# A change to a kernel

A Trainium2 kernel in Tile for eight cores. Each change is traced through the code before it is run; then its result is given, and at the end why.

## The inputs

From the reference program:

~~~python
kernel_name = 'mk_flamingo_gated_d2_seqx_r4_914268'
~~~

The reference program's inputs, by name, type and shape, before any split over the cores:

~~~text
x: bfloat16 [8, 512, 256]
ctx_1024: bfloat16 [8, 1601, 256]
g_xattn: bfloat16 [2]
g_ffn: bfloat16 [2]
L0_xattn_Wv: bfloat16 [256, 256]
L0_xattn_Wk: bfloat16 [256, 256]
L0_xattn_Wq: bfloat16 [256, 256]
L0_xattn_Wo: bfloat16 [256, 256]
L0_xattn_bo: bfloat16 [256]
L0_ffn_Wr: bfloat16 [256, 4]
L0_ffn_br: bfloat16 [4]
L0_ffn_We1: bfloat16 [4, 256, 1024]
L0_ffn_be1: bfloat16 [4, 1024]
L0_ffn_We2: bfloat16 [4, 1024, 256]
L0_ffn_be2: bfloat16 [4, 256]
L1_xattn_Q_weight: bfloat16 [256, 256]
L1_xattn_K_weight: bfloat16 [256, 256]
L1_xattn_V_weight: bfloat16 [256, 256]
L1_xattn_Q_A: bfloat16 [16, 256]
L1_xattn_Q_B: bfloat16 [256, 16]
L1_xattn_K_A: bfloat16 [16, 256]
L1_xattn_K_B: bfloat16 [256, 16]
L1_xattn_V_A: bfloat16 [16, 256]
L1_xattn_V_B: bfloat16 [256, 16]
L1_xattn_O_weight: bfloat16 [256, 256]
L1_ffn_gamma: bfloat16 [256]
L1_ffn_beta: bfloat16 [256]
L1_ffn_w_q: bfloat16 [2048, 256]
L1_ffn_keys: bfloat16 [8, 64, 2, 128]
L1_ffn_key_in: bfloat16 [4096, 256]
L1_ffn_key_out: bfloat16 [4096, 256]
~~~

## The kernel

This version passes the check below. Parts that the changes do not touch are left out, as marked.

~~~python
from contextlib import ExitStack
import ml_dtypes
import numpy as np
import concourse.bass as bass
import concourse.tile as tile
from concourse import mybir
from concourse.kernels.custom_comms.mesh import tile_mesh_allgather_device
F32 = mybir.dt.float32
BF = mybir.dt.bfloat16
I32 = mybir.dt.int32
ALU = mybir.AluOpType
ACTF = mybir.ActivationFunctionType
AX = mybir.AxisListType
P = 128
S = 512
D = 256
NK = 1601
KT = 13
KLAST = NK - 12 * P
H = 16
NB = 4
LN_EPS = 1e-5
GROUPS = [list(range(8))]
SAFE = 60.0
SLOT_NS = 1000
CH = [(0, 512), (512, 512), (1024, 512), (1536, NK - 1536)]
def input_shard_spec():
    ax = ("core_a", "core_b", "hbm")
    return {"x": (ax, None, None), "ctx_1024": (ax, None, None)}
def kernel(tc, ins, outs):
    nc = tc.nc
    V, A, G, T = nc.vector, nc.scalar, nc.gpsimd, nc.tensor
    out = outs[0]
    def kn(kt):
        return P if kt < 12 else KLAST
    def inline(arr, name):
        return nc.inline_tensor(arr, name=name)[:, :]
    with ExitStack() as top:
        const = top.enter_context(tc.sbuf_pool(name="const", bufs=1))
        small = top.enter_context(tc.sbuf_pool(name="small", bufs=4))
        def ctile(shape, dt, name, pool=const):
            return pool.tile(shape, dt, name=name, tag=name)
# ... lines 43 to 54 left out
        G.memset(neghalf[:], -0.5)
        zz = ctile([P, P], BF, "zz")
        G.memset(zz[:], 0.0)
        idx64 = ctile([P, 1, 64], I32, "idx64")
        iohi = ctile([P, P, 2], BF, "iohi")
        with ExitStack() as ph1:
            w1 = ph1.enter_context(tc.sbuf_pool(name="w1", bufs=1))
            st0 = ph1.enter_context(tc.sbuf_pool(name="st0", bufs=1))
            def load_w(key, eng, pool=w1):
                t = ctile([P, 2, D], BF, "raw_" + key, pool)
                eng.dma_start(out=t[:], in_=ins[key][:, :].rearrange("(c p) d -> p c d", p=P))
                return t
            ctx = ctile([P, KT, D], BF, "ctx", st0)
            wk = load_w("L0_xattn_Wk", nc.scalar, st0)
            for k0 in (0, 4, 8):
                nc.sync.dma_start(out=ctx[:, k0 : k0 + 4, :], in_=ins["ctx_1024"][0, k0 * P : (k0 + 4) * P, :].rearrange("(t p) d -> p t d", p=P))
            wq = load_w("L0_xattn_Wq", nc.scalar, st0)
            nc.sync.dma_start(out=ctx[0:KLAST, 12, :], in_=ins["ctx_1024"][0, 12 * P : NK, :])
# ... lines 73 to 102 left out
            nc.sync.dma_start(out=iota4[:], in_=inline(np.tile(np.arange(4, dtype=np.float32), (P, 1)), "c_iota4"))
# ... lines 104 to 146 left out
            def stats(src, mv):
                st = small.tile([P, 6], F32, name="ln_st", tag="ln_st")
                V.bn_stats(out=st[:], in_=src)
                V.bn_aggr(out=mv, in_=st[:])
            def rstd(mv, n):
                ve = small.tile([P, n], F32, name="ln_ve", tag=f"ln_ve{n}")
                V.tensor_scalar(out=ve[:].unsqueeze(2), in0=mv, scalar1=LN_EPS, scalar2=None, op0=ALU.add)
                rs = small.tile([P, n], F32, name="ln_rs", tag=f"ln_rs{n}")
                G.tensor_tensor(out=rs[:], in0=ve[:], in1=neghalf[:, 0:n], op=ALU.pow)
                return rs
            def layernorm(src, dst):
                mv = small.tile([P, 1, 2], F32, name="ln_mv", tag="ln_mv")
                stats(src, mv[:, 0, :])
                rs = rstd(mv[:, :, 1:2], 1)
                V.tensor_scalar(out=dst, in0=src, scalar1=mv[:, 0, 0:1], scalar2=rs[:], op0=ALU.subtract, op1=ALU.mult)
            def tview(tp):
                return tp.rearrange("p (dc oc) q -> p dc (oc q)", oc=2)
            big = ph1.enter_context(tc.sbuf_pool(name="big", bufs=2))
            ps_s = ph1.enter_context(tc.psum_pool(name="ps_s", bufs=2))
            ps_a = ph1.enter_context(tc.psum_pool(name="ps_a", bufs=1))
            ps_m = ph1.enter_context(tc.psum_pool(name="ps_m", bufs=3))
            order = ExitStack()
            order.enter_context(tc.manual_schedule(engines={mybir.EngineType.PE, mybir.EngineType.Activation}))
            def mm_ps():
                return ps_m.tile([P, 512], F32, name="mm", tag="mm")
            def tr_ps():
                return ps_m.tile([P, 8, P], BF, name="mmt", tag="mm")
            def sc_ps():
                return ps_s.tile([P, 2, 512], F32, name="sc", tag="sc")
            def acopy(out, in_):
                A.copy(out=out, in_=in_)
            def vcopy(out, in_):
                V.tensor_copy(out=out, in_=in_)
            def transpose_to(dst, src):
                tp = tr_ps()
                for c in range(2):
                    T.transpose(out=tp[:, c, :], in_=src[:, c * P : (c + 1) * P], identity=ident[:])
                V.tensor_copy(out=dst, in_=tp[:, 0:2, :])
            def wtrans(src):
                tp = tr_ps()
                for dc in range(2):
                    for oc in range(2):
                        T.transpose(out=tp[:, dc * 2 + oc, :], in_=src[:, oc, dc * P : (dc + 1) * P], identity=ident[:])
                return tp[:, 0:4, :]
            def padded(dst, tp, copy):
                for dc in range(2):
                    copy(out=dst[:, dc, :, 0:16], in_=tp[:, 2 * dc : 2 * dc + 2, :].rearrange("p o (h j) -> p (o h) j", j=16))
            xn4 = st0.tile([P, 4, D], BF, name="xn4")
            layernorm(x_sb[:, 0, :], xn4[:, 0, :])
            for k0 in range(0, KT, 4):
                G.memset(vv[:, k0 : min(k0 + 4, KT), :, 16:32], 0.0)
                G.memset(vv[:, k0 : min(k0 + 4, KT), :, 16:17], 1.0)
            G.iota(idx64[:], pattern=[[0, 1], [1, 64]], base=0, channel_multiplier=0)
            G.iota(iohi[:], pattern=[[1, P], [0, 2]], base=0, channel_multiplier=0, allow_small_or_imprecise_dtypes=True)
            def warm(n):
                wt = mm_ps()
                for _ in range(n):
                    T.matmul(out=wt[:], lhsT=zz[:], rhs=zz[:].unsqueeze(1).to_broadcast([P, 4, P]), start=True, stop=True)
            warm(13)
            def ctx_t(ci, copy):
                tp = tr_ps()
                for i, kt in enumerate(range(4 * ci, min(4 * ci + 4, KT))):
                    for c in range(2):
                        T.transpose(out=tp[:, c * 4 + i, 0 : kn(kt)], in_=ctx[0 : kn(kt), kt, c * P : (c + 1) * P], identity=ident[0 : kn(kt), 0 : kn(kt)])
                c0, n = CH[ci]
                copy(ctxT[:, :, c0 : c0 + n], tp.rearrange("p (c i) q -> p c (i q)", c=2)[:, :, 0:n])
            def k_mm(o, Gi, ci):
                c0, n = CH[ci]
                for c in range(2):
                    T.matmul(out=o, lhsT=wkT[:, c, 4 * Gi : 4 * Gi + 4, :].rearrange("p g j -> p (g j)"), rhs=ctxT[:, c, c0 : c0 + n], start=c == 0, stop=c == 1)
            def k_ev_v(out, in_):
                V.tensor_scalar(out=out, in0=in_, scalar1=aug[:], scalar2=None, op0=ALU.add)
            def k_ev_a(out, in_):
                A.activation(out=out, in_=in_, func=ACTF.Identity, bias=aug[:])
            qbd = {}
            def build_qbd(b):
                if b not in qbd:
                    qbd[b] = big.tile([P, 4, 256], BF, name="qbd", tag="qbd", bufs=2)
                for g in range(2):
                    V.tensor_scalar(out=qbd[b][:, :, g * P : (g + 1) * P], in0=qT[:, :, b * P : (b + 1) * P], scalar1=pmask[:, g : g + 1], scalar2=None, op0=ALU.mult)
# ... lines 227 to 236 left out
            for Gi in range(4):
                pk = mm_ps() if Gi < 2 else sc_ps()[:, 0, :]
                k_mm(pk[:, 0:512] if Gi < 2 else pk, Gi, 0)
                (k_ev_v if Gi % 2 else k_ev_a)(kT[:, Gi, 0:512], pk[:, 0:512] if Gi < 2 else pk)
            def q_rest(part):
                if part == 0:
                    mv3 = small.tile([P, 3, 2], F32, name="mv3", tag="mv3", bufs=1)
# ... lines 244 to 248 left out
                elif part == 1:
# ... lines 250 to 253 left out
                    vcopy(xnT[:].rearrange("p c (t q) -> p c t q", q=P)[:, :, 1:4, :], tq[:].rearrange("p (c t) q -> p c t q", c=2)[:, :, 1:4, :])
                else:
                    for Gi in (0, 1) if part == 2 else (2, 3):
                        pq = mm_ps()
                        for c in range(2):
# ... lines 259 to 262 left out
            flag = ctile([1, 1], I32, "flag", w1)
            def v_mm(k0):
                pv = mm_ps()
                k1 = min(k0 + 2, KT)
                for kt in range(k0, k1):
                    for c in range(2):
                        T.matmul(out=pv[0 : kn(kt), 256 * (kt - k0) : 256 * (kt - k0) + 256], lhsT=ctxT[:, c, kt * P : kt * P + kn(kt)], rhs=wvT[:, c, :], start=c == 0, stop=c == 1)
                n = kn(k1 - 1)
                A.copy(out=vv[0:n, k0:k1, :, 0:16], in_=pv[0:n, 0 : 256 * (k1 - k0)].rearrange("p (k h j) -> p k h j", h=H, j=16))
            def k_pair(ci, pr):
                for k in range(2):
                    pk = mm_ps()
                    k_mm(pk[:], 2 * pr + k, ci)
                    c0, n = CH[ci]
                    k_ev_v(kT[:, 2 * pr + k, c0 : c0 + n], pk[:])
            def k_last():
                pk = mm_ps()
                c0, n = CH[3]
                for Gi in range(4):
                    k_mm(pk[:, 128 * Gi : 128 * Gi + n], Gi, 3)
                k_ev_v(kT[:, :, c0 : c0 + n], pk.rearrange("p (g q) -> p g q", g=4)[:, :, 0:n])
            def k_absmax(ci):
                c0, n = CH[ci]
                V.tensor_reduce(out=kc[:, :, ci], in_=kT[:, :, c0 : c0 + n], axis=AX.X, op=ALU.max, apply_absolute_value=True)
            def guard_flag():
                V.tensor_reduce(out=kq[:, 0, :], in_=kc[:], axis=AX.X, op=ALU.max)
                pr4 = ctile([P, 4], F32, "pr4", w1)
                V.tensor_tensor(out=pr4[:], in0=kq[:, 0, :], in1=kq[:, 1, :], op=ALU.mult)
                pr16 = ctile([P, 4, 4], F32, "pr16", w1)
                V.tensor_tensor(out=pr16[:], in0=pr4[:].unsqueeze(2).to_broadcast([P, 4, 4]), in1=gmask[:].unsqueeze(1).to_broadcast([P, 4, 4]), op=ALU.mult)
                return pr16
            def guard_flag2(pr16):
                pg = mm_ps()
                T.matmul(out=pg[0:1, 0:16], lhsT=onesf[:], rhs=pr16[:].rearrange("p a b -> p (a b)"), start=True, stop=True)
                bmax = ctile([1, 1], F32, "bmax", w1)
                V.tensor_reduce(out=bmax[:], in_=pg[0:1, 0:16], axis=AX.X, op=ALU.max)
                V.tensor_scalar(out=flag[:], in0=bmax[:], scalar1=float(SAFE * 16.0), scalar2=None, op0=ALU.is_gt)
            def setup1():
# ... lines 301 to 331 left out
                v_mm(10)
                V.tensor_reduce(out=kq[:, 1, :], in_=qT[:], axis=AX.X, op=ALU.max, apply_absolute_value=True)
                pr16 = guard_flag()
                yield
# ... lines 336 to 339 left out
            def fallback(acc):
# ... lines 341 to 343 left out
                mx = small.tile([P, 256], F32, name="mx", tag="mx", bufs=1)
                mh = small.tile([P, 64], F32, name="mh", tag="mh", bufs=1)
                mz = st0.tile([P, 4, 4, 32], BF, name="mz", tag="mz", bufs=1)
                kg = big.tile([P, NK], BF, name="p1", tag="p1", bufs=1)
                qg = big.tile([P, P], BF, name="fq", tag="fq", bufs=1)
                V.memset(mz[:], 0.0)
                with tc.For_i(0, 4, 1) as Gi:
                    V.tensor_copy(out=kg[:], in_=kf[:, bass.ds(Gi * NK, NK)])
                    with tc.For_i(0, 4, 1) as t:
                        V.tensor_copy(out=qg[:], in_=qf[:, bass.ds(Gi * S + t * P, P)])
                        for g in range(4):
                            r = slice(32 * g, 32 * g + 17)
                            for ci, (c0, n) in enumerate(CH):
                                pm = mm_ps()
                                T.matmul(out=pm[:, 0:n], lhsT=qg[r, :], rhs=kg[r, c0 : c0 + n], start=True, stop=True, tile_position=(32 * g, 0))
                                V.tensor_reduce(out=mx[:, bass.ds(t * 64 + Gi * 16 + (g * 4 + ci), 1)], in_=pm[:, 0:n], axis=AX.X, op=ALU.max)
                V.tensor_reduce(out=mh[:], in_=mx[:].rearrange("p (h c) -> p h c", c=4), axis=AX.X, op=ALU.max, negate=True)
                for t in range(4):
                    V.tensor_copy(out=mz[:, :, :, 16], in_=mh[:, 16 * t : 16 * t + 16].rearrange("p (G g) -> p G g", g=4))
# ... lines 363 to 367 left out
                build_qbd(1)
                T.matmul(out=acc[:], lhsT=zz[:], rhs=zz[:].unsqueeze(1).to_broadcast([P, 4, P]), start=True, stop=False, skip_group_check=True)
                kg = big.tile([P, 4, P], BF, name="fk", tag="fk", bufs=1)
                vg = big.tile([P, H, 32], BF, name="fv", tag="fv", bufs=1)
                def tile_(kt, n, last):
# ... lines 373 to 376 left out
                    for u in range(2):
                        sc = sc_ps()
                        for j in range(2):
                            for k in range(2):
                                r = slice(64 * k, 64 * k + 64)
                                T.matmul(
                                    out=sc[0:n, k, 256 * j : 256 * j + 256], lhsT=kg[r, 2 * u + j, 0:n],
                                    rhs=qbd[0][r, 2 * u + j, :], start=True, stop=True, tile_position=(64 * k, 0),
                                )
                        pt = big.tile([P, 2, 2, 2, P], BF, name="pt", tag="pt", bufs=4)
                        A.activation(out=pt[0:n], in_=sc[0:n].rearrange("p k (j g q) -> p k j g q", g=2, q=P), func=ACTF.Exp, scale=1.0 / 16.0)
                        pts.append(pt)
                    for j in range(4):
                        for g in range(4):
                            T.matmul(
                                out=acc[32 * g : 32 * g + 32, j * P : (j + 1) * P],
                                lhsT=vg[0:n, 4 * j + g, :], rhs=pts[j // 2][0:n, g // 2, j % 2, g % 2, :],
                                start=False, stop=last, tile_position=(0, 32 * g), skip_group_check=True,
                            )
                with tc.For_i(0, 12, 1) as kt:
                    tile_(kt, P, False)
                tile_(12, KLAST, True)
            def setup2():
                tp = tr_ps()
# ... lines 401 to 425 left out
                for nm, raw in (("V", Vw), ("Q", Qw), ("K", Kw)):
# ... lines 427 to 429 left out
                    bT = w1.tile([16, 2, P], BF, name="bT" + nm)
# ... lines 431 to 434 left out
                    for c in range(2):
                        T.matmul(out=pe[:, c * D : (c + 1) * D], lhsT=bT[:, c, :], rhs=loraA[nm][:], start=True, stop=True)
                    V.tensor_tensor(out=e[:], in0=raw[:], in1=pe[:].rearrange("p (c d) -> p c d", c=2), op=ALU.add)
                    eff[nm] = e
# ... lines 439 to 446 left out
            def quad(t):
                sh = list(t.shape)
                if len(sh) == 4:
                    return t[:].rearrange("p c h j -> p (c h j)").rearrange("p (i d) -> p i d", d=D)
                return t[:].rearrange("p c s -> p (c s)").rearrange("p (i d) -> p i d", d=D)
            loads = []
            def prefetch3():
                spare = [big.tile([P, 4, D], BF, name=f"kin{i}", tag=f"kin{i}", bufs=1) for i in range(6)]
                bufs = [quad(wkT), quad(wqT), xn4[:], quad(xnT)] + [t[:] for t in spare]
                for i in range(12):
                    buf = bufs[i % len(bufs)]
                    if i < 8:
                        src = ins["L1_ffn_key_in"][:, :].rearrange("(p l) d -> p l d", l=32)[:, 4 * i : 4 * i + 4, :]
                    else:
                        src = ins["L1_ffn_w_q"][(i - 8) * 512 : (i - 7) * 512, :].rearrange("(b p) d -> p b d", p=P)
                    loads.append((buf, src))
                for buf, src in loads[: len(bufs)]:
                    nc.sync.dma_start(out=buf, in_=src)
# ... lines 465 to 468 left out
            def prefetch_out():
                src = ins["L1_ffn_key_out"][:, :].rearrange("(p l) d -> p l d", l=32)
                for i in range(4):
                    nc.sync.dma_start(out=ko[i // 2][:, 8 * (i % 2) : 8 * (i % 2) + 8, :], in_=src[:, 8 * i : 8 * i + 8, :])
            def setup3():
                n0 = 10
                for i in range(8):
                    tp = tr_ps()
                    kin = loads[i][0]
                    for c in range(2):
                        for k in range(4):
                            T.transpose(out=tp[:, c * 4 + k, :], in_=kin[:, k, c * P : (c + 1) * P], identity=ident[:])
                    (acopy if i % 2 else vcopy)(out=key_inT[:, :, 4 * i : 4 * i + 4, :], in_=tp.rearrange("p (c i) q -> p c i q", c=2))
                    if n0 + i < len(loads):
                        nc.sync.dma_start(out=loads[n0 + i][0], in_=loads[n0 + i][1])
# ... lines 484 to 491 left out
                for half in range(4):
                    wqp = loads[8 + half][0]
                    for dc in range(2):
                        pe = mm_ps()
                        for h in range(4):
                            T.matmul(out=pe[:, h * 64 : (h + 1) * 64], lhsT=wqp[:, h, dc * P : (dc + 1) * P], rhs=k4[:, 4 * (half % 2) + h, :, half // 2], start=True, stop=True)
                        A.copy(out=Wc[:, dc, half * 256 : (half + 1) * 256], in_=pe[:, 0:256])
                    yield 300
            M = {"pe": 0.0, "act": 0.0}
            ends = [0.0, 0.0]
            ready = {}
            lock = {"moe": False, "l1": False}
            def act_add(ns):
                M["act"] = max(M["act"], M["pe"]) + ns
                return M["act"]
            def rest(b, acc):
                oT = big.tile([P, 512], BF, name="oT", tag="oT")
# ... lines 509 to 514 left out
                rc = small.tile([P, H], F32, name="rc", tag="rc")
                V.reciprocal(out=rc[:], in_=t4[:, :, 16])
                at = big.tile([P, D], BF, name="at", tag="at")
                V.tensor_tensor(out=at[:].rearrange("p (h j) -> p h j", j=16), in0=t4[:, :, 0:16], in1=rc[:].unsqueeze(2).to_broadcast([P, H, 16]), op=ALU.mult)
                yield 260, 900
                aT = big.tile([P, 2, P], BF, name="aT", tag="aT")
                transpose_to(aT[:], at[:])
                yield 130, 450
                x1 = big.tile([P, D], F32, name="x1", tag="x1")
                x2 = big.tile([P, D], F32, name="x2", tag="x2")
                xT1 = big.tile([P, 2, P], BF, name="xT1", tag="xT1")
                xT2 = big.tile([P, 2, P], BF, name="xT2", tag="xT2")
# ... lines 527 to 530 left out
                xn = big.tile([P, D], BF, name="xn", tag="xn")
# ... lines 532 to 538 left out
                lg = small.tile([P, 8], F32, name="lg", tag="lg")
                G.memset(lg[:], -3.0e38)
                V.tensor_tensor(out=lg[:, 0:4], in0=pl[:, 0:4], in1=br[:], op=ALU.add)
                m8 = small.tile([P, 8], F32, name="m8", tag="m8")
                V.max(out=m8[:], in_=lg[:])
                i8 = small.tile([P, 8], mybir.dt.uint32, name="i8", tag="i8")
                V.max_index(out=i8[:], in_max=m8[:], in_values=lg[:])
                ixf = small.tile([P, 1], F32, name="ixf", tag="ixf")
                V.tensor_copy(out=ixf[:], in_=i8[:, 0:1])
                mk = big.tile([P, 4], F32, name="mk", tag="mk")
                V.tensor_scalar(out=mk[:], in0=iota4[:], scalar1=ixf[:], scalar2=th[:, 2:3], op0=ALU.is_equal, op1=ALU.mult)
                def up(e, hf, h1):
                    ph = mm_ps()
                    for f in range(4):
                        for c in range(2):
                            T.matmul(out=ph[:, f * P : (f + 1) * P], lhsT=We1[:, e, c, (hf * 4 + f) * P : (hf * 4 + f + 1) * P], rhs=xT1[:, c, :], start=c == 0, stop=c == 1)
                    k = e * 8 + hf * 4
                    V.tensor_tensor(
                        out=h1[:, hf * 4 : hf * 4 + 4, :], in0=ph[:].rearrange("p (f q) -> p f q", f=4),
                        in1=ncol[:, k : k + 4].unsqueeze(2).to_broadcast([P, 4, P]), op=ALU.max,
                    )
                def down(e, h1):
                    po = mm_ps()
                    for f in range(8):
                        T.matmul(out=po[:, 0:D], lhsT=h1[:, f, :], rhs=We2[:, e, f, :], start=f == 0, stop=False, skip_group_check=True)
                    for dc in range(2):
                        T.matmul(out=po[:, dc * P : (dc + 1) * P], lhsT=rsel[:, 2 * e + dc, :], rhs=cb[:], start=False, stop=True, skip_group_check=True)
                    V.scalar_tensor_tensor(out=x2[:], in0=po[:, 0:D], scalar=mk[:, e : e + 1], in1=(x1 if e == 0 else x2)[:], op0=ALU.mult, op1=ALU.add)
                while lock["moe"]:
                    yield 0, 300
                lock["moe"] = True
                prev = None
                for e in range(4):
                    h1 = big.tile([P, 8, P], BF, name="h1", tag="h1", bufs=3)
# ... lines 573 to 581 left out
                xn = big.tile([P, D], BF, name="xn", tag="xn")
# ... lines 583 to 587 left out
                tT = big.tile([P, 2, P], BF, name="tT", tag="tT")
# ... lines 589 to 593 left out
                yield 260, 600
                while lock["l1"]:
                    yield 0, 300
                lock["l1"] = True
                m4 = small.tile([P, 4], F32, name="m4", tag="m4")
                s1 = big.tile([P, NK], F32, name="s1", tag="s1", bufs=1)
                for ci, (c0, n) in enumerate(CH):
# ... lines 601 to 604 left out
                    if ci % 2:
                        yield 524, 0 if ci < 2 else 1700
                nm = small.tile([P, 1], F32, name="nm", tag="nm")
                V.tensor_reduce(out=nm[:], in_=m4[:], axis=AX.X, op=ALU.max, negate=True)
                yield 0, 300
                p1 = big.tile([P, NK], BF, name="p1", tag="p1", bufs=1)
                den = small.tile([P, 2], F32, name="den", tag="den")
                A.activation(out=p1[:, 0:1024], in_=s1[:, 0:1024], func=ACTF.Exp, bias=nm[:], accum_out=den[:, 0:1])
                e1 = act_add(1040)
                yield 0, 0 if final else 1000
                A.activation(out=p1[:, 1024:NK], in_=s1[:, 1024:NK], func=ACTF.Exp, bias=nm[:], accum_out=den[:, 1:2])
                rd = small.tile([P, 1], F32, name="rd", tag="rd")
# ... lines 617 to 621 left out
                p1T = big.tile([P, KT, P], BF, name="p1T", tag="p1T", bufs=1)
                for k0, k1 in ((0, 8), (8, 13)):
                    tp = tr_ps()
                    for kt in range(k0, k1):
                        T.transpose(out=tp[0 : kn(kt), kt - k0, :], in_=p1[:, kt * P : kt * P + kn(kt)], identity=ident[:])
                    if k1 == 8:
                        V.tensor_copy(out=p1T[:, 0:8, :], in_=tp[:])
                    else:
                        V.tensor_copy(out=p1T[:, 8:12, :], in_=tp[:, 0:4, :])
                        V.tensor_copy(out=p1T[0:KLAST, 12, :], in_=tp[0:KLAST, 4, :])
                    yield (530, max(0, e2 + 150 - M["pe"] - 530)) if k1 == 8 else (330, 600)
                pc = mm_ps()
                for dc in range(2):
                    for kt in range(KT):
                        T.matmul(out=pc[:, dc * P : (dc + 1) * P], lhsT=ctx[0 : kn(kt), kt, dc * P : (dc + 1) * P], rhs=p1T[0 : kn(kt), kt, :], start=kt == 0, stop=kt == KT - 1)
                pcT = big.tile([P, 2, P], BF, name="pcT", tag="pcT", bufs=1)
# ... lines 638 to 643 left out
                xn = big.tile([P, D], BF, name="xn", tag="xn")
                layernorm(x3[:, b, :], xn[:])
                lock["l1"] = False
                yield 260, 2500
                transpose_to(xT3[:, :, b * P : (b + 1) * P], xn[:])
# ... lines 649 to 652 left out
            def step(g):
                c = next(g, None)
                if c is None:
                    active.remove(g)
                    return 0
                cost, lat = c if isinstance(c, tuple) else (c, 400)
                M["pe"] += cost
                ready[g] = M["pe"] + lat
                return cost
            def pick(gens):
                for g in gens:
                    if ready.get(g, 0.0) <= M["pe"]:
                        return g
                return None
            def slot(budget=SLOT_NS):
                while budget > 0:
                    g = pick(active)
                    if g is None:
                        break
                    budget -= step(g)
            pend = []
            accs = {}
            def av(b, kt, pts):
                if kt == 0 and b not in accs:
                    accs[b] = ps_a.tile([P, 512], F32, name="acc", tag="acc")
# ... lines 678 to 680 left out
                for j in range(4):
                    for g in range(4):
                        T.matmul(
                            out=acc[32 * g : 32 * g + 32, j * P : (j + 1) * P],
                            lhsT=vv[0:n, kt, 4 * j + g, :], rhs=pts[j // 2][0:n, g // 2, j % 2, g % 2, :],
                            start=kt == 0 and j == 0, stop=kt == KT - 1, tile_position=(0, 32 * g), skip_group_check=True,
                        )
                if kt == KT - 1 and b > 0:
                    active.append(rest(b, acc))
                    step(active[-1])
            def scores(b, kt, u):
                n = kn(kt)
                M["pe"] = max(M["pe"], ends[-2] + 100) + 370
                ends.append(act_add(904))
                sc = sc_ps()
                for j in range(2):
                    for k in range(2):
                        r = slice(64 * k, 64 * k + 64)
                        T.matmul(
                            out=sc[0:n, k, 256 * j : 256 * j + 256], lhsT=kT[r, 2 * u + j, kt * P : kt * P + n],
                            rhs=qbd[b][r, 2 * u + j, :], start=True, stop=True, tile_position=(64 * k, 0),
                        )
                pt = big.tile([P, 2, 2, 2, P], BF, name="pt", tag="pt", bufs=4)
                A.activation(out=pt[0:n], in_=sc[0:n].rearrange("p k (j g q) -> p k j g q", g=2, q=P), func=ACTF.Exp, scale=1.0 / 16.0)
                return pt
            def hot(n):
                wt = sc_ps()
                for _ in range(n):
                    T.matmul(out=wt[:, 0, :], lhsT=zz[:], rhs=zz[:].unsqueeze(1).to_broadcast([P, 4, P]), start=True, stop=True)
            s1gen = setup1()
            dve = ExitStack()
            dve.enter_context(tc.manual_schedule(engines={mybir.EngineType.DVE}))
            fill = setup3()
            for b in range(NB):
                for kt in range(KT):
                    if b == 0 and kt == KT - 1:
                        for _ in s1gen:
                            pass
                        fv = nc.values_load(flag[0:1, 0:1], min_val=0, max_val=1)
                        tc.mark_branch_hint_location("fb", hint="LikelyTaken")
                        build_qbd(1)
                        dve.close()
                    elif kt == 6 and 1 <= b < NB - 1:
                        build_qbd(b + 1)
                    p0 = scores(b, kt, 0)
                    if b == 0:
                        next(s1gen, None)
                        if kt == 8:
                            active.append(setup2())
                        slot()
                    p1_ = scores(b, kt, 1)
                    if pend:
                        av(*pend.pop(0))
                    pend.append((b, kt, (p0, p1_)))
                    if b:
                        slot()
                if b == 0:
                    while pend:
                        av(*pend.pop(0))
                    with tc.If(fv != 0, label="fb"):
                        fallback(accs[0])
                    prefetch3()
                    active.append(rest(0, accs[0]))
                    step(active[-1])
            while pend:
                av(*pend.pop(0))
            prefetch_out()
            final.append(1)
            filling = True
            while active:
                g = pick(active)
                if g is not None:
                    step(g)
                    continue
                gap = min(ready[g] for g in active) - M["pe"]
                if filling and gap > 300:
                    c = next(fill, None)
                    filling = c is not None
                    M["pe"] += c or 0
                else:
                    if gap > 800:
                        hot(int(gap) // 400)
                    M["pe"] += gap
            order.close()
            for _ in fill:
                pass
        with ExitStack() as ph2:
            t1 = ph2.enter_context(tc.sbuf_pool(name="t1", bufs=1))
            tb = ph2.enter_context(tc.sbuf_pool(name="tb", bufs=2))
            ps_w = ph2.enter_context(tc.psum_pool(name="ps_w", bufs=3))
            ps_m = ph2.enter_context(tc.psum_pool(name="ps_m2", bufs=2))
            def two():
                return ps_w.tile([P, 2, 512], F32, name="two", tag="two")
            mine = t1.tile([P, 4], F32, name="mine")
            for c in range(2):
                V.bn_aggr(out=mine[:, 2 * c : 2 * c + 2], in_=bst[:, c].rearrange("p b s -> p (b s)"))
            sqm = t1.tile([P, 2], F32, name="sqm")
            mv2 = mine[:].rearrange("p (c s) -> p c s", s=2)
            V.tensor_tensor(out=sqm[:], in0=mv2[:, :, 0], in1=mv2[:, :, 0], op=ALU.mult)
            V.tensor_tensor(out=mv2[:, :, 1], in0=mv2[:, :, 1], in1=sqm[:], op=ALU.add)
            every = t1.tile([P, 8, 4], F32, name="every")
            tile_mesh_allgather_device(tc, every[:], mine[:], "R p f -> S p R f", replica_groups=GROUPS)
            tot = t1.tile([P, 2, 2], F32, name="tot")
            V.tensor_reduce(out=tot[:].rearrange("p c s -> p (c s)"), in_=every[:].rearrange("p r f -> p f r"), axis=AX.X, op=ALU.add)
            V.tensor_scalar(out=tot[:], in0=tot[:], scalar1=0.125, scalar2=None, op0=ALU.mult)
            var = t1.tile([P, 2], F32, name="var")
            V.tensor_tensor(out=var[:], in0=tot[:, :, 0], in1=tot[:, :, 0], op=ALU.mult)
            V.tensor_tensor(out=var[:], in0=tot[:, :, 1], in1=var[:], op=ALU.subtract)
            V.tensor_scalar(out=var[:], in0=var[:], scalar1=0.0, scalar2=1e-5, op0=ALU.max, op1=ALU.add)
            rst = t1.tile([P, 2], F32, name="rst")
            G.tensor_tensor(out=rst[:], in0=var[:], in1=neghalf[:, 0:2], op=ALU.pow)
            sc_a = t1.tile([P, 2], F32, name="sc_a")
            sc_b = t1.tile([P, 2], F32, name="sc_b")
            V.tensor_tensor(out=sc_a[:], in0=rst[:], in1=cols[:, 32:34], op=ALU.mult)
            V.tensor_tensor(out=sc_b[:], in0=tot[:, :, 0], in1=sc_a[:], op=ALU.mult)
            V.tensor_tensor(out=sc_b[:], in0=cols[:, 34:36], in1=sc_b[:], op=ALU.subtract)
            xbn = t1.tile([P, 2, S], BF, name="xbn")
            for c in range(2):
                V.tensor_scalar(out=xbn[:, c, :], in0=xT3[:, c, :], scalar1=sc_a[:, c : c + 1], scalar2=sc_b[:, c : c + 1], op0=ALU.mult, op1=ALU.add)
            ph2.enter_context(tc.manual_schedule(engines={mybir.EngineType.PE, mybir.EngineType.Activation, mybir.EngineType.DVE}))
            gl = t1.tile([P, 32, S], BF, name="gl")
            def gelu(i0, i1):
                for i in range(i0, i1):
                    po = two()
                    for k in range(2):
                        for c in range(2):
                            T.matmul(out=po[:, k, :], lhsT=key_inT[:, c, 2 * i + k, :], rhs=xT3[:, c, :], start=c == 0, stop=c == 1)
                    A.activation(out=gl[:, 2 * i : 2 * i + 2, :], in_=po[:], func=ACTF.Gelu)
            st = [dict() for _ in range(4)]
            def sims(t):
                sp = two()
                for n in range(2):
                    for c in range(2):
                        T.matmul(out=sp[:, n, :], lhsT=xbn[:, c, t * P : (t + 1) * P], rhs=Wc[:, c, n * 512 : (n + 1) * 512], start=c == 0, stop=c == 1)
                st[t]["sp"] = sp
            def top_a(t):
                sp = st[t]["sp"]
                emb = tb.tile([P, 16, 64], I32, name="emb", tag="emb", bufs=1)
                V.scalar_tensor_tensor(out=emb[:], in0=sp[:].bitcast(I32).rearrange("p a (b c) -> p (a b) c", c=64), scalar=-64, in1=idx64[:].to_broadcast([P, 16, 64]), op0=ALU.bitwise_and, op1=ALU.bitwise_or)
                tops = tb.tile([P, 16, 8], F32, name="tops", tag="tops")
                for i in range(16):
                    V.max(out=tops[:, i, :], in_=emb[:, i, :].bitcast(F32))
                ti = tb.tile([P, 2, 8, 8], I32, name="ti", tag="ti")
                tf = tops[:].rearrange("p (s h) a -> p s h a", s=2)
                tI = tops[:].bitcast(I32).rearrange("p (s h) a -> p s h a", s=2)
                V.tensor_scalar(out=ti[:, 0], in0=tI[:, 0], scalar1=63, scalar2=6, op0=ALU.bitwise_and, op1=ALU.logical_shift_left)
                V.tensor_scalar(out=ti[:, 1], in0=tI[:, 1], scalar1=63, scalar2=None, op0=ALU.bitwise_and)
                cs = tb.tile([P, 8, 28], F32, name="cs", tag="cs")
                ci = tb.tile([P, 8, 28], I32, name="ci", tag="ci")
                for (src, dst, op) in ((tf, cs, ALU.add), (ti, ci, ALU.bitwise_or)):
                    V.tensor_tensor(
                        out=dst[:, :, 0:16].rearrange("p h (a b) -> p h a b", b=8),
                        in0=src[:, 0, :, 0:2].unsqueeze(3).to_broadcast([P, 8, 2, 8]),
                        in1=src[:, 1].unsqueeze(2).to_broadcast([P, 8, 2, 8]), op=op,
                    )
                    V.tensor_tensor(
                        out=dst[:, :, 16:28].rearrange("p h (a b) -> p h a b", b=2),
                        in0=src[:, 0, :, 2:8].unsqueeze(3).to_broadcast([P, 8, 6, 2]),
                        in1=src[:, 1, :, 0:2].unsqueeze(2).to_broadcast([P, 8, 6, 2]), op=op,
                    )
                ce = tb.tile([P, 8, 28], I32, name="ce", tag="ce")
                V.scalar_tensor_tensor(out=ce[:].rearrange("p h a -> p (h a)"), in0=cs[:].bitcast(I32).rearrange("p h a -> p (h a)"), scalar=-4096, in1=ci[:].rearrange("p h a -> p (h a)"), op0=ALU.bitwise_and, op1=ALU.bitwise_or)
                t2 = tb.tile([P, 8, 8], F32, name="t2", tag="t2")
                for h in range(8):
                    V.max(out=t2[:, h, :], in_=ce[:, h, :].bitcast(F32))
                dd = tb.tile([P, 8, 8], F32, name="dd", tag="dd")
                V.tensor_tensor(out=dd[:], in0=t2[:], in1=t2[:, :, 0:1].to_broadcast([P, 8, 8]), op=ALU.subtract)
                ei = tb.tile([P, 2, 64], I32, name="ei", tag="ei")
                t2i = t2[:].bitcast(I32).rearrange("p h r -> p (h r)")
                V.tensor_scalar(out=ei[:, 0, :], in0=t2i, scalar1=5, scalar2=127, op0=ALU.logical_shift_right, op1=ALU.bitwise_and)
                V.tensor_scalar(out=ei[:, 1, :], in0=t2i, scalar1=31, scalar2=None, op0=ALU.bitwise_and)
                eb = tb.tile([P, 3, 64], BF, name="eb", tag="eb")
                V.tensor_copy(out=eb[:, 0:2, :], in_=ei[:])
                st[t].update(dd=dd, eb=eb)
            def exps(t):
                A.activation(out=st[t]["dd"][:], in_=st[t]["dd"][:], func=ACTF.Exp)
            def top_b(t):
                dd, eb = st[t]["dd"], st[t]["eb"]
                sm = tb.tile([P, 8], F32, name="sm", tag="sm")
                V.tensor_reduce(out=sm[:], in_=dd[:], axis=AX.X, op=ALU.add)
                V.reciprocal(out=sm[:], in_=sm[:])
                V.tensor_tensor(out=eb[:, 2, :].rearrange("p (h r) -> p h r", r=8), in0=dd[:], in1=sm[:].unsqueeze(2).to_broadcast([P, 8, 8]), op=ALU.mult)
            def top_c(t):
                tr(t, 2, 3)
                oj, w2 = st[t]["oj"], st[t]["eT"][:, 2, :].rearrange("p (g t) -> p g t", t=2)
                (V if t == 3 else G).tensor_tensor(out=oj[:], in0=oj[:], in1=w2.unsqueeze(2).to_broadcast([P, 32, 32, 2]), op=ALU.mult)
            def tr(t, j0, j1):
                if "eT" not in st[t]:
                    st[t]["eT"] = tb.tile([P, 3, 64], BF, name="eT", tag="eT")
                tp = ps_m.tile([P, 8, P], BF, name="mm2t", tag="mm2")
                for half in range(2):
                    r = slice(64 * half, 64 * half + 64)
                    for j in range(j0, j1):
                        T.transpose(out=tp[r, j, 0:64], in_=st[t]["eb"][r, j, :], identity=ident[r, r])
                V.tensor_copy(out=st[t]["eT"][:, j0:j1, :], in_=tp[:, j0:j1, 0:64])
            def onehot_j(t):
                oj = tb.tile([P, 32, 32, 2], BF, name="oj", tag="oj")
                lo2 = st[t]["eT"][:, 1, :].rearrange("p (g t) -> p g t", t=2)
                V.tensor_tensor(out=oj[:], in0=iohi[:, 0:32, :].unsqueeze(1).to_broadcast([P, 32, 32, 2]), in1=lo2.unsqueeze(2).to_broadcast([P, 32, 32, 2]), op=ALU.is_equal)
                st[t].update(oj=oj, cc=tb.tile([P, 32, P], BF, name="cc", tag="cc"), ws=[])
            def onehot_i(t, c0=0, c1=4):
                if c0 == 0:
                    st[t]["oi"] = tb.tile([P, 32, P, 2], BF, name="oi", tag="oi")
                oi = st[t]["oi"]
                hi2 = st[t]["eT"][:, 0, :].rearrange("p (g t) -> p g t", t=2)
                for g0 in range(8 * c0, 8 * c1, 8):
                    gs = slice(g0, g0 + 8)
                    V.tensor_tensor(out=oi[:, gs], in0=iohi[:].unsqueeze(1).to_broadcast([P, 8, P, 2]), in1=hi2[:, gs].unsqueeze(2).to_broadcast([P, 8, P, 2]), op=ALU.is_equal)
            def weights(t, keep=0):
                oi, oj = st[t]["oi"], st[t]["oj"]
                if keep:
                    st[t]["py"] = ps_m.tile([P, 512], F32, name="mm2", tag="mm2")
                for k in range(4):
                    wp = two()
                    for i in range(16):
                        tg, t2_ = (k * 16 + i) // 2, i % 2
                        for half in range(2):
                            r = slice(64 * half, 64 * half + 64)
                            T.matmul(out=wp[:, half, i * 32 : (i + 1) * 32], lhsT=oi[r, tg, :, t2_], rhs=oj[r, tg, :, t2_], start=True, stop=True, tile_position=(64 * half, 0))
                    for _ in range(keep + 3 if keep and k == 3 else keep):
                        T.matmul(out=st[t]["py"][:], lhsT=zz[:], rhs=zz[:].unsqueeze(1).to_broadcast([P, 4, P]), start=True, stop=True)
                    ws = tb.tile([P, 2, 32, 16], BF, name="ws", tag="ws", bufs=8)
                    A.copy(out=ws[:], in_=wp[:].rearrange("p s (t l) -> p s l t", l=32))
                    st[t]["ws"].append(ws)
            def mults(t):
                for k in range(4):
                    (G if k < (3, 3, 2, 0)[t] else V).tensor_tensor(
                        out=st[t]["cc"][:].rearrange("p l (s t) -> p s l t", s=2)[:, :, :, k * 16 : (k + 1) * 16],
                        in0=st[t]["ws"][k][:],
                        in1=gl[:, :, t * P : (t + 1) * P].rearrange("p l (s t) -> p s l t", s=2)[:, :, :, k * 16 : (k + 1) * 16],
                        op=ALU.mult,
                    )
            def project(t):
                py = st[t].get("py") or ps_m.tile([P, 512], F32, name="mm2", tag="mm2")
                for lo in range(32):
                    T.matmul(out=py[:, 0:D], lhsT=st[t]["cc"][:, lo, :], rhs=ko[lo // 16][:, lo % 16, :], start=lo == 0, stop=lo == 31)
                st[t]["py"] = py
            def store(t):
                outt = tb.tile([P, D], BF, name="outt", tag="outt")
                V.scalar_tensor_tensor(out=outt[:], in0=st[t]["py"][:, 0:D], scalar=th[:, 3:4], in1=x3[:, t, :], op0=ALU.mult, op1=ALU.add)
                allo = tb.tile([P, 8, D], BF, name="allo", tag="allo")
                tile_mesh_allgather_device(tc, allo[:], outt[:], "R p f -> S p R f", replica_groups=GROUPS)
                nc.sync.dma_start(out=out[:, t * P : (t + 1) * P, :].rearrange("r p d -> p r d"), in_=allo[:])
            gelu(0, 3)
            sims(0)
            sims(1)
            top_a(0)
            gelu(3, 9)
            tr(0, 0, 2)
            gelu(9, 16)
            top_a(1)
            onehot_j(0)
            onehot_i(0)
            tr(1, 0, 2)
            exps(0)
            exps(1)
            top_b(0)
            top_c(0)
            onehot_j(1)
            top_b(1)
            top_c(1)
            sims(2)
            weights(0)
            onehot_i(1)
            top_a(2)
            exps(2)
            tr(2, 0, 2)
            mults(0)
            weights(1)
            onehot_j(2)
            onehot_i(2)
            top_b(2)
            top_c(2)
            sims(3)
            project(0)
            top_a(3)
            exps(3)
            mults(1)
            tr(3, 0, 2)
            weights(2)
            project(1)
            store(0)
            onehot_j(3)
            top_b(3)
            onehot_i(3, 0, 2)
            top_c(3)
            onehot_i(3, 2, 4)
            mults(2)
            store(1)
            weights(3, keep=1)
            project(2)
            mults(3)
            project(3)
            store(2)
            store(3)
~~~

## The check

Each version is built for the chip and then run in the instruction-level simulator with its race detector on. The run must end, and the outputs must be finite and agree with the reference within bounds. A version can fail by a data race, a semaphore race, a deadlock, NaN or inf, wrong values, a read of memory that it has not written, or a refusal by the build. The simulator fills memory that was never written with NaN and refuses most reads of bytes that still belong to an earlier tile. Tile gives a tile its slot at its first write; tiles of one tag take their slots in the order in which the code first writes them, while other ready work may be reordered; a deadlock over slots is found when the kernel is built. The race detector takes semaphore waits and drains, with what follows from them, as order. Queue order serves between TensorE's matmuls and transposes, except in the row-tile case below; on another engine it does not order a compute instruction's write after an earlier compute instruction's read, whatever the distance. It also counts as data races, when nothing orders them, two engines on one PSUM bank and 32-partition quadrant, reads included; two matmuls from different row tiles of one tiling mode into one bank and quadrant; and two Pool instructions in which different Q7 cores both read or both write the same 16 partitions, the cores being counted from each operand's start partition. A wait on an engine's compute instruction covers its earlier compute instructions. Most reads of SBUF or PSUM bytes last written under another tensor's name are refused, padding included.

## Change 1, to the kernel above

~~~diff
--- before.py
+++ after.py
@@ -886,19 +886,15 @@
                 for g0 in range(8 * c0, 8 * c1, 8):
                     gs = slice(g0, g0 + 8)
                     V.tensor_tensor(out=oi[:, gs], in0=iohi[:].unsqueeze(1).to_broadcast([P, 8, P, 2]), in1=hi2[:, gs].unsqueeze(2).to_broadcast([P, 8, P, 2]), op=ALU.is_equal)
-            def weights(t, keep=0):
+            def weights(t, k0=0, k1=4):
                 oi, oj = st[t]["oi"], st[t]["oj"]
-                if keep:
-                    st[t]["py"] = ps_m.tile([P, 512], F32, name="mm2", tag="mm2")
-                for k in range(4):
+                for k in range(k0, k1):
                     wp = two()
                     for i in range(16):
                         tg, t2_ = (k * 16 + i) // 2, i % 2
                         for half in range(2):
                             r = slice(64 * half, 64 * half + 64)
                             T.matmul(out=wp[:, half, i * 32 : (i + 1) * 32], lhsT=oi[r, tg, :, t2_], rhs=oj[r, tg, :, t2_], start=True, stop=True, tile_position=(64 * half, 0))
-                    for _ in range(keep + 3 if keep and k == 3 else keep):
-                        T.matmul(out=st[t]["py"][:], lhsT=zz[:], rhs=zz[:].unsqueeze(1).to_broadcast([P, 4, P]), start=True, stop=True)
                     ws = tb.tile([P, 2, 32, 16], BF, name="ws", tag="ws", bufs=8)
                     A.copy(out=ws[:], in_=wp[:].rearrange("p s (t l) -> p s l t", l=32))
                     st[t]["ws"].append(ws)
@@ -910,9 +906,9 @@
                         in1=gl[:, :, t * P : (t + 1) * P].rearrange("p l (s t) -> p s l t", s=2)[:, :, :, k * 16 : (k + 1) * 16],
                         op=ALU.mult,
                     )
-            def project(t):
+            def project(t, l0=0, l1=32):
                 py = st[t].get("py") or ps_m.tile([P, 512], F32, name="mm2", tag="mm2")
-                for lo in range(32):
+                for lo in range(l0, l1):
                     T.matmul(out=py[:, 0:D], lhsT=st[t]["cc"][:, lo, :], rhs=ko[lo // 16][:, lo % 16, :], start=lo == 0, stop=lo == 31)
                 st[t]["py"] = py
             def store(t):
@@ -926,9 +922,9 @@
             sims(1)
             top_a(0)
             gelu(3, 9)
+            top_a(1)
             tr(0, 0, 2)
             gelu(9, 16)
-            top_a(1)
             onehot_j(0)
             onehot_i(0)
             tr(1, 0, 2)
@@ -946,30 +942,34 @@
             exps(2)
             tr(2, 0, 2)
             mults(0)
+            sims(3)
             weights(1)
             onehot_j(2)
             onehot_i(2)
             top_b(2)
+            project(0)
             top_c(2)
-            sims(3)
-            project(0)
+            mults(1)
+            store(0)
+            project(1)
             top_a(3)
+            weights(2)
             exps(3)
-            mults(1)
             tr(3, 0, 2)
-            weights(2)
-            project(1)
-            store(0)
+            store(1)
             onehot_j(3)
+            onehot_i(3, 0, 2)
             top_b(3)
-            onehot_i(3, 0, 2)
             top_c(3)
+            mults(2)
+            weights(3, 0, 2)
             onehot_i(3, 2, 4)
-            mults(2)
-            store(1)
-            weights(3, keep=1)
-            project(2)
+            project(2, 0, 8)
+            weights(3, 2, 3)
+            project(2, 8, 16)
+            weights(3, 3, 4)
+            project(2, 16, 32)
+            store(2)
             mults(3)
             project(3)
-            store(2)
             store(3)
~~~

### Trace

Step 1. The diff in order.
- `weights(t, k0, k1)`: the k loop becomes a range. The `keep` matmuls and the early `py` tile (tag "mm2") go.
- `project(t, l0, l1)`: the lo loop becomes a range. `start=lo == 0` and `stop=lo == 31` stay.
- `top_a(1)` moves ahead of `tr(0, 0, 2)` and `gelu(9, 16)` (tags two, emb, eb, dd).
- `sims(3)` moves ahead of `weights(1)`. `project(0)`, `mults(1)`, `store(0)`, `project(1)` and `store(1)` move earlier (tags mm2, cc, ws, outt, allo).
- The t=3 tail splits: `weights(3)` in three calls, `project(2)` in three calls, `onehot_i(3, 2, 4)` between them.
- No shape, pool or bufs value changes, so no space total grows.

Step 2. Ranges. Does the split of `weights(3)` read `oi` before it is written? `onehot_i(3, 0, 2)` runs g0 = 0, 8 and writes g 0..15. `weights(3, 0, 2)` has k=0,1, so `tg = (k * 16 + i) // 2` runs 0..15. `onehot_i(3, 2, 4)` keeps the same tile, because only `c0 == 0` allocates, and writes 16..31. k=2 reads 16..23 and k=3 reads 24..31, both later in the code. Each read has its writer ahead, and the `ws` list is filled in order 0, 1, 2, 3.

Step 3. `project(2)` runs lo 0..7, 8..15, 16..31. The first call finds no "py", allocates it and stores it; the later calls get it back. The expression `st[t].get("py") or ...` was already evaluated with a stored tile for t=3 under `keep`. Only lo=0 has start and only lo=31 has stop, so all 32 products go to one tile.

Step 4. Can `weights(3, 2, 3)`, issued while that group is open, clear its bits? Its matmuls have `start=True` into `wp`, tag "two". The Trainium skill's PSUM page limits the clear to the 2 KiB bank containing the output. "two" is 3 × 2 banks and "mm2" is 2 × 1 bank, eight disjoint banks in all. The open group's bits stay set and lo=8 adds.

Step 5. Row tiles. `wp[:, half, ...]` has row tile 0 in its first bank and row tile 64 in its second. A reused "two" slot keeps that parity, and its new writer waits for the `A.copy` that read the old tile. `py` takes 128-row matmuls in another bank. In `tr`, the two halves write partitions 0..63 and 64..127, different quadrants. No two row tiles of one tiling mode meet here in one bank and quadrant.

Step 6. Slots of "two" (3). PE, Activation and DVE follow code order here, so an allocation is safe if fewer than three tiles are live in code order. At `gelu(3, 9)`, S0 is already read by `top_a(0)` in code, and S1 is live plus one rotating tile. `top_a(1)` now frees S1 before `gelu(9, 16)`, which loosens the old order. S2 is live through `weights(0)` until `top_a(2)`. S3 is live through `weights(1)` until `top_a(3)`, leaving two slots for the four `wp` tiles, each released by its copy. S2 is gone before `sims(3)`. The count never needs a fourth slot.

Step 7. Slots of "mm2" (2). `project(0)` opens py0. `top_c(2)` then calls `tr(2, 2, 3)`, making two live; its tp is released by the `V.tensor_copy` right after. `store(0)` reads py0 before `project(1)` opens py1. `tr(3, 0, 2)` comes inside py1's life: again two. `store(1)` frees py1 before `top_c(3)`'s tp. py2 opens at `project(2, 0, 8)` with no tr until `store(2)`. py3 follows `store(2)`. Two slots suffice at every point.

Step 8. DVE-written pairs (2 slots). `top_a(1)` makes eb0/eb1 and dd0/dd1 live together, which fills two. `top_a(2)` needs eb0 and dd0 free: `top_b(0)` and `top_c(0)` stand ahead. `top_a(3)` needs eb1 and dd1: `top_b(1)` and `top_c(1)` stand ahead. `emb` has one slot, but its readers, the sixteen `V.max`, end inside each `top_a`. eT2 at `tr(2, 0, 2)` follows all reads of eT0, and eT3 follows `onehot_i(1)` and `top_c(1)`.

Step 9. oi, oj and cc (2 slots). oi2 and oj2 follow `weights(0)`. oi3 and oj3 need oi1 and oj1, last read by `weights(1)`, and that comes before. cc2 is first written in `mults(2)`, after `project(0)`; cc3 in `mults(3)`, after `project(1)`. First writes stay in t order.

Step 10. ws (8 slots). `weights(0)` and `weights(1)` fill eight. `weights(2)` needs the four of `mults(0)`, ahead in code. `weights(3, 0, 2)` needs slots of `mults(1)`, also ahead. The Pool part of `mults` is not in manual order, but each release depends only on work earlier in code.

Step 11. A cross-engine cycle? `project(0)` on PE now precedes `tr(2, 2, 3)`. It waits for cc0, whose DVE part is in `mults(0)`, ahead of `top_b(2)`. DVE's tr copy waits for that transpose, and the transpose waits only for eb2. `store(0)` on DVE waits for `project(0)`, already ahead on PE. `mults(1)` with k=3 on DVE waits for a copy in `weights(1)`, also ahead. `exps(3)` follows the `weights(2)` copies on Activation, and those need oj2 from Pool, whose inputs are all earlier. Every wait points backwards in the code, so no cycle forms.

Step 12. Is `oj[3]` scaled before `weights(3, 0, 2)`? `onehot_j(3)`, `top_b(3)` and `top_c(3)` all come first, and the last multiplies on DVE because `t == 3`. The index one-hot moved above `top_b(3)` reads only eT column 0, filled by `tr(3, 0, 2)`. The later column-2 copy touches other bytes. The weights are therefore complete.

Step 13. Stores. The gathers still run 0, 1, 2, 3. outt2 and allo2 reuse the slots of t=0, released by its gather and by the output DMA. The helper's inside is not printed, but its operands and call order do not change. On DVE, `store(2)` precedes `mults(3)` and needs `project(2)`.

Step 14. Removed `keep` matmuls. They wrote zero products into py3's bank, and `project(3)` began with `start=True` anyway. No value and no needed wait goes with them.

Step 15. Weighing. The lines left out in the setup code and `rest` feed tiles that the diff leaves alone. The riskiest new access is the open py2 group with `weights(3)` matmuls inside it; it is closed by `wp = two()` placing those in other banks and by `start=lo == 0` firing once. Next is py0 beside the tp of `top_c(2)`, which fits two slots exactly. The forecast is a pass.

Verdict before the run: it passes the check (chance of passing: 89 in 100).

### Result

The version passed the check.

## Why change 1 passed

A near version deadlocked:

~~~text
concourse.bass_interp.DeadlockException: Deadlock detected!
Tile mm2t_4717 (needed by I-4718, InstMatmult from kernel.py::874) is waiting for a slot of tag 'mm2' of pool 'ps_m2' (bufs=2); all of that tag's slots are held by mm2_4454, mm2_4496.
If the tiles on a line above must be live at the same time, raise bufs= for their tag or give some of them another tag.
Core 0, ins I-4719, InstMatmult from kernel.py::874 deadlocked waiting for instruction I-4718, InstMatmult from kernel.py::874 to start in instruction I-4719
Core 0, ins I-4720, InstMatmult from kernel.py::874 deadlocked waiting for instruction I-4719, InstMatmult from kernel.py::874 to start in instruction I-4720
[cut]
~~~

From that version to this one:

~~~diff
--- before.py
+++ after.py
@@ -951,4 +951,5 @@
             top_c(2)
             mults(1)
+            store(0)
             project(1)
             top_a(3)
@@ -956,5 +957,4 @@
             exps(3)
             tr(3, 0, 2)
-            store(0)
             store(1)
             onehot_j(3)
~~~

The tightest place is tag "mm2" of `ps_m2`, which has two slots. `project(0)` opens one accumulator, and its last reader is the `V.scalar_tensor_tensor` in `store(0)`. `project(1)` opens a second, last read in `store(1)`. `tr(3, 0, 2)` then needs a slot for its transposes while the second is still unread. This version places `store(0)` before `project(1)`, so at `tr(3, 0, 2)` only one accumulator is live.

The near version issues `project(1)` and then `tr(3, 0, 2)` before `store(0)`. Its message says that `mm2t_4717` waits while `mm2_4454` and `mm2_4496` hold both slots. Only `project` now names a tile `mm2`, and `project(2)` comes later, so these are the tiles of `project(0)` and `project(1)`. PE, Activation and DVE are under `manual_schedule`. The DVE copy that ends `tr` stands ahead of `store(0)` and waits for the transpose. The transpose waits for a slot, and the first slot to come free would be released by `store(0)`.

The rule comes from the message (both slots held, bufs=2) and the code's order: a third tile cannot have a slot when the readers that would release the two held slots stand, on an in-order engine, behind the reader of that third tile. The near version was stopped without a result, so nothing of it was shown on a chip (not run).

The trace in hindsight. The forecast was right. Step 7 decided it: "`store(0)` reads py0 before `project(1)` opens py1", and the near version breaks exactly that order. Step 11 has one false phrase, "the transpose waits only for eb2". It also needs a "mm2" slot, so the `V.tensor_copy` of `tr(2, 0, 2)` must have released its tile, and it stands behind `project(0)` on PE. Both stand earlier in the code, so the conclusion holds. Recounting 3 × 2 + 2 × 1 gives the eight banks of step 4, and the ws and cc reuse in steps 9 and 10 holds. Step 13 rests on the unprinted gather helper, and step 15 on left-out setup lines. The pass settles both doubts for the simulator only.

To carry over. When projections, stores and transposes that share one PSUM tag are reordered under a manual schedule, list the live tiles in code order at each new allocation. Check that the reader releasing a slot stands ahead of the copy that waits for the new tile.
